# A change to a kernel

A Trainium2 kernel in raw Bass. Each change is traced through the code before it is run; then its result is given, and at the end why.

## The inputs

From the reference program:

~~~python
kernel_name = 'mk_decoder_postln_d2_seqx_r4_89a94b'
~~~

The reference program's inputs, by name, type and shape:

~~~text
x: float32 [8, 256, 512]
ctx_2048: float32 [8, 256, 512]
L0_attn_w_qkv: float32 [1536, 512]
L0_attn_w_out: float32 [512, 512]
L0_xattn_Wq: float32 [512, 512]
L0_xattn_bq: float32 [512]
L0_xattn_Wkv: float32 [512, 1024]
L0_xattn_bkv: float32 [1024]
L0_xattn_Wp: float32 [512, 512]
L0_xattn_bp: float32 [512]
L0_ffn_W0: float32 [2048, 512]
L0_ffn_bias0: float32 [2048]
L0_ffn_W1: float32 [512, 2048]
L0_ffn_bias1: float32 [512]
L1_attn_W_in: float32 [512, 1024]
L1_attn_conv_w: float32 [512, 512, 4]
L1_attn_conv_b: float32 [512]
L1_attn_W_x: float32 [512, 160]
L1_attn_W_dt: float32 [128, 512]
L1_attn_b_dt: float32 [512]
L1_attn_A_log: float32 [512, 16]
L1_attn_D: float32 [512]
L1_attn_W_out: float32 [512, 512]
L1_xattn_Wq: float32 [512, 512]
L1_xattn_Wg: float32 [512, 512]
L1_xattn_bg: float32 [512]
L1_xattn_Wkv: float32 [1024, 512]
L1_xattn_Wo: float32 [512, 512]
L1_ffn_gate: float32 [8, 512]
L1_ffn_expert_bias: float32 [8]
L1_ffn_w1: float32 [8, 256, 512]
L1_ffn_w2: float32 [8, 512, 256]
L1_ffn_w3: float32 [8, 256, 512]
L1_ffn_shared_w1: float32 [256, 512]
L1_ffn_shared_w2: float32 [512, 256]
L1_ffn_shared_w3: float32 [256, 512]
~~~

## The kernel

This version passes the check below. Parts that the changes do not touch are left out, as marked.

~~~python
from contextlib import ExitStack
import concourse.bass as bass
from concourse import mybir
F32 = mybir.dt.float32
F16 = mybir.dt.float16
BF16 = mybir.dt.bfloat16
I16 = mybir.dt.int16
U8 = mybir.dt.uint8
ALU = mybir.AluOpType
ACT = mybir.ActivationFunctionType
AX = mybir.AxisListType
P = 128
B, S, D = 8, 256, 512
T = B * S
TT = T // P
TB = S // P
# ... lines 17 to 24 left out
ONE = 1
# ... lines 26 to 108 left out
class Phase:
    def __init__(self, nc, name, side):
        self.nc, self.name, self.side = nc, name, side
        self.stack, self.scratch, self.sems = ExitStack(), ExitStack(), []
        self.late_vector = self.late_pool = self.late_sync = lambda eng: None
# ... lines 114 to 147 left out
def self_attention(nc, A, x_in, x_out):
    K, V, Y, Q = range(4)
    TURNS = 3 * KD + TB
    with Phase(nc, "sa", "left") as p:
# ... lines 152 to 160 left out
        oT_ps = p.sem("oT_ps"); oT_sb = p.sem("oT_sb"); y_done = p.sem("y_done")
        chain_s = p.sem("chain_s"); chain_n = p.sem("chain_n"); chain_y = p.sem("chain_y"); v_waited = p.sem("v_waited")
        def finish(eng):
            eng.wait_ge(stored, ONE + 16 * B)
        def shifted(v, n):
# ... lines 166 to 177 left out
            ins.then_inc(y_done, 1)
# ... lines 179 to 183 left out
        def late_sync(sp):
            sp.wait_ge(y_done, ONE + B)
            sp.dma_start(tokens(x_out, B - 1), y_out[:, :, :]).then_inc(stored, 16)
        p.finish, p.late_vector, p.late_pool, p.late_sync = finish, late_vector, late_pool, late_sync
        behind, ahead = yield p
# ... lines 189 to 235 left out
        def _(sp):
# ... lines 237 to 242 left out
            def step(n, s, post, back, after, later):
                if post:
                    sp.wait_ge(y_done, ONE + n - 1)
# ... lines 246 to 249 left out
                if post and not (isinstance(n, int) and n == B):
                    sp.wait_ge(y_done, ONE + n)
# ... lines 252 to 263 left out
        def _(pe):
            pe.wait_ge(consts, ONE + 16)
            def step(n, s, post, back, after, later):
                def scores(n, s, j):
# ... lines 268 to 270 left out
                    for at, q_at, k_at, width in ((0, 0, 0, P), (P, P, 0, S)):
                        for r in range(HQ):
                            rows = slice(r * HD, (r + 1) * HD)
# ... lines 274 to 286 left out
                def values(j):
# ... lines 288 to 291 left out
                    for to, t, part, start, stop in ((0, 0, 0, True, True), (1, 0, 1, True, False), (1, 1, 2, False, True)):
                        for r in range(HQ):
                            rows = slice(r * HD, (r + 1) * HD)
# ... lines 295 to 298 left out
                def quarter(use, i, there):
                    half = i // 2
                    if i % 2 == 0:
                        pe.wait_ge(wide_free[half], ONE + uses(n, use))
                    b = early(n, use)
                    if b is not None:
# ... lines 305 to 307 left out
                        for c in range(KD):
                            ins = pe.matmul(wide[half][:, (i % 2) * S:(i % 2 + 1) * S],
                                            ahead.w_kv[:, c, D + i * P:D + (i + 1) * P], ahead.early_c[b][:, c, :],
                                            start=(c == 0), stop=(c == KD - 1))
                        if i % 2 == 1:
                            ins.then_inc(wide_full[half], 1)
                        return
                    if not there:
                        if i % 2 == 1:
                            pe.sem_inc(wide_full[half], 1)
                            pe.sem_inc(wide_free[half], 1)
                        return
                    out = wide[half]
# ... lines 321 to 326 left out
                    else:
                        src, w = (xT[1 - s], w_qkv[2]) if use == V else (oT[1 - s], w_out)
                        for c in range(KD // 2) if i % 2 == 0 else range(KD // 2, KD):
                            ins = pe.matmul(out[:, :], src[:, c, half * P:(half + 1) * P], w[:, c, :],
                                            start=(c == 0), stop=(c == KD - 1))
                    if i % 2 == 1:
                        ins.then_inc(wide_full[half], 1)
# ... lines 334 to 369 left out
        def _(act):
# ... lines 371 to 380 left out
            def step(n, s, post, back, after, later):
                def keep(use, i):
# ... lines 383 to 388 left out
                    act.activation(out, src, ACT.Copy).then_inc(wide_free[i], 1)
# ... lines 390 to 398 left out
                for j, use in enumerate((K, V, Y, Q)):
# ... lines 400 to 411 left out
                    if back:
# ... lines 413 to 415 left out
                        act.activation(oT[s][:, j, :], oT_psum[:, :], ACT.Copy).then_inc(oT_sb, 1)
# ... lines 417 to 491 left out
def cross_projections(nc, A, x_in, keep):
    MOVES = 1 + TB * H // 8
    with Phase(nc, "xp", "right") as p:
# ... lines 495 to 537 left out
        behind, ahead = yield p
# ... lines 539 to 568 left out
        def _(sp):
            behind.late_sync(sp)
            behind.finish(sp)
# ... lines 572 to 590 left out
        def _(pe):
# ... lines 592 to 610 left out
            def half(out, t, src, w):
# ... lines 612 to 615 left out
            def step(n, s, has_move):
# ... lines 617 to 620 left out
                half(wide[2], 0, cT[s], w_kv)
# ... lines 622 to 624 left out
                half(wide[2], 1, cT[s], w_kv).then_inc(k_ps, 1)
# ... lines 626 to 639 left out
                half(wide[1], 0, xT, w_q)
                if has_move:
                    move(n - 1, 1 - s, *((1, 3) if later else (4, MOVES)))
                half(wide[1], 1, xT, w_q).then_inc(q_ps, 1)
# ... lines 644 to 666 left out
        def _(act):
            act.wait_ge(consts, ONE + 48)
            act.activation(keep.ident_b[:, :], keep.ident[:, :], ACT.Copy).then_inc(ident_b_ready, 1)
            def move_out(n, s, start, end):
                if start == 0:
                    act.wait_ge(kept, ONE + n * 32)
                for u in range(start, end):
                    act.wait_ge(moved, ONE + n * MOVES + u + 1)
                    bank = vt_ps[(n_banks(s) + u) % 2]
                    if u == 0:
                        ins = act.activation(flat(qT[:, :, :]), flat(bank[:, :, :]), ACT.Copy)
                    else:
                        t, first = (u - 1) // 2, (u - 1) % 2 * 8
                        ins = act.activation(kT[:, first:first + 8, t * P:(t + 1) * P],
                                             flat(bank[:, :, :])[0:3 * HD, :].rearrange("p (h c) -> p h c", c=P), ACT.Copy)
                    ins.then_inc(move_read, 1)
            def step(n, s, has_move):
# ... lines 684 to 688 left out
                act.activation(flat(xT[:, :, :]), flat(wide[0][:, :, :]), ACT.Copy).then_inc(xT_sb, 1)
# ... lines 690 to 693 left out
            for i in range(B):
                act.wait_ge(vt_ready, ONE + i + 1)
                act.activation(ahead.v_int[:, i * TB:(i + 1) * TB, :].rearrange("p t d -> p (t d)"),
                               vt_ps[i % 2][:, :, :].rearrange("p t d -> p (t d)"), ACT.Copy, scale=WHOLE)\
# ... lines 698 to 700 left out
        def _(v):
            behind.late_vector(v)
# ... lines 703 to 744 left out
            def rounded(i):
                v.wait_ge(v_scaled, ONE + i + 1)
                v.tensor_scalar(vT_int[:, :, i * 2 * S:(i + 1) * 2 * S], quarter(i, slice(0, KD)), ROUND, None,
# ... lines 748 to 757 left out
        def _(g):
            behind.late_pool(g)
# ... lines 760 to 784 left out
def cross_heads(nc, keep):
    with Phase(nc, "xh", "left") as p:
# ... lines 787 to 797 left out
        def load(sp, h, s):
            for a in range(3):
                rows = slice(a * HD, (a + 1) * HD)
# ... lines 801 to 807 left out
        behind, ahead = yield p
# ... lines 809 to 861 left out
        def _(pe):
# ... lines 863 to 872 left out
            def score_to_use(h, s, t, half, fresh):
                if not fresh:
                    pe.wait_ge(exp_done, ONE + h * 2 * TT + 2 * t + half - 1)
                score(sc[half], s, t, half * KEYS, KEYS).then_inc(sc_ready, 1)
# ... lines 877 to 915 left out
        def _(act):
            def body(h, s, first, last):
                for t in range(TT):
# ... lines 919 to 921 left out
                    for half in (0, 1):
                        act.wait_ge(sc_ready, ONE + h * 2 * TT + 2 * t + half + 1)
                        out, scores = prob[t % RING][:, half * KEYS:(half + 1) * KEYS], sc[half][:, :]
# ... lines 925 to 927 left out
                        act.activation(out, scores, ACT.Exp,
                                       bias=bias[t % RING][:, :], scale=scale[s][:, t:t + 1],
                                       accum_out=total[s][:, half, t:t + 1]).then_inc(exp_done, 1)
# ... lines 931 to 933 left out
        def _(v):
            def finish(h, s):
                chain = Chain(v, chain_o, 2, h)
                v.wait_ge(exp_done, ONE + (h + 1) * 2 * TT)
                chain(v.tensor_tensor(both[:, :], total[s][:, 0, :], total[s][:, 1, :], ALU.add))
                chain(v.reciprocal(inv[:, :], both[:, :]))
                chain.end()
                v.wait_ge(tile_done, ONE + (h + 1) * TT)
                v.tensor_tensor(ahead.o[:, :, bass.ds(h * HD, HD)], o[:, :, :], each(inv[:, :], HD), ALU.mult)\
                    .then_inc(o_read, 1)
            def body(h, s, first, last):
                for t in range(TT):
# ... lines 946 to 952 left out
                    if t == LAG + 1 and not first:
                        finish(h - 1, (s - 1) % SLOTS)
            heads(v, body)
            finish(H - 1, (H - 1) % SLOTS)
# ... lines 957 to 1003 left out
def cross_output(nc, A, x_in, x_out, keep):
    with Phase(nc, "xo", "right") as p:
# ... lines 1006 to 1015 left out
        xb_ready = p.sem("xb_ready"); y_done = p.sem("y_done"); chain_v = p.sem("chain_v")
# ... lines 1017 to 1034 left out
        def scaled(v, n, chain):
# ... lines 1036 to 1042 left out
            ins.then_inc(y_done, 1)
# ... lines 1044 to 1051 left out
        def store(sp, n):
            sp.wait_ge(y_done, ONE + n + 1)
            sp.dma_start(tokens(x_out, n), y_out[n % 2][:, :, :]).then_inc(stored[n % 2], 16)
        def late_sync(sp):
            store(sp, B - 1)
        p.fetch_piece, p.pieces, p.o, p.finish = fetch_piece, KD + 3, heads_out, both_stored(stored, B // 2)
        p.late_vector, p.late_pool, p.late_sync = late_vector, late_pool, late_sync
        behind, ahead = yield p
# ... lines 1060 to 1064 left out
        def _(sp):
            ahead.fetch(sp)
            for n in range(B):
                if n >= 1 and n + 1 < B:
                    sp.wait_ge(y_done, ONE + n)
# ... lines 1070 to 1112 left out
        def _(act):
            def bring(n):
# ... lines 1115 to 1117 left out
                for m in range(KD):
                    ins = act.activation(oT[n % 2][:, m, :], oT_psum[n % 2][:, m, :], ACT.Copy,
# ... lines 1120 to 1145 left out
def gelu_ffn(nc, A, x_in, x_out):
# ... lines 1147 to 1149 left out
    with Phase(nc, "gf", "left") as p:
# ... lines 1151 to 1168 left out
        y_ps = p.sem("y_ps"); y_read = p.sem("y_read"); y_done = p.sem("y_done"); chain_v = p.sem("chain_v")
# ... lines 1170 to 1189 left out
        def top(act, i):
            w, _, c = chunks[i]
            act.wait_ge(w_loaded[i % 2], ONE + 16 * (i // 2) + 16)
            act.activation(part(w, c, 0), whole[i % 2][:, :], ACT.Copy).then_inc(top_ready, 1)
# ... lines 1194 to 1199 left out
        def middle(act, i):
            w, _, c = chunks[i]
            act.wait_ge(rest_ready, ONE + i + 1)
            act.activation(part(w, c, 1), rests[i % 2], ACT.Copy).then_inc(mid_ready, 1)
# ... lines 1204 to 1209 left out
        p.finish = both_stored(stored, B // 2)
        def normalised(v, chain, n, s):
            return normalise(v, chain, y_out[:, s, :, :], y_out[:, s, :, :], ln, n).then_inc(y_done, 1)
# ... lines 1213 to 1219 left out
        def late_sync(sp):
            sp.wait_ge(y_done, ONE + B)
            sp.dma_start(tokens(x_out, B - 1), y_out[:, 1, :, :]).then_inc(stored[1], 16)
        p.late_vector, p.late_pool, p.late_sync = late_vector, late_pool, late_sync
        behind, ahead = yield p
# ... lines 1225 to 1243 left out
        def _(sp):
            behind.late_sync(sp)
            behind.finish(sp)
# ... lines 1247 to 1250 left out
            def store(pair, s):
                sp.wait_ge(y_done, ONE + pair * 2 + s + 1)
# ... lines 1253 to 1259 left out
        def _(g):
            behind.late_pool(g)
            inverse_roots(g, ln, B - 1)
        @block.tensor
        def _(pe):
# ... lines 1265 to 1269 left out
            def step(n, s, more):
# ... lines 1271 to 1283 left out
                if more:
# ... lines 1285 to 1298 left out
        def _(act):
            def turned(n):
                act.wait_ge(xT_ps, ONE + n + 1)
                act.wait_ge(hid_ps, ONE + n * HALVES)
                act.activation(flat(xT[:, :, :]), flat(xT_psum[:, :, :]), ACT.Copy).then_inc(xT_sb, 1)
            def step(n, s, more):
# ... lines 1305 to 1312 left out
                if more:
# ... lines 1314 to 1319 left out
        def _(v):
            for i in range(p.inside, len(chunks)):
                remainder(v, i)
            behind.late_vector(v)
# ... lines 1324 to 1344 left out
def state_space(nc, A, x_in, x_out, hold):
# ... lines 1346 to 1356 left out
    with Phase(nc, "ss", "right") as p:
# ... lines 1358 to 1378 left out
        y_done = p.sem("y_done"); offset_ready = p.sem("offset_ready"); chain_y = p.sem("chain_y"); waited = p.sem("waited")
# ... lines 1380 to 1394 left out
        def finish(eng):
            eng.wait_ge(stored, ONE + 16 * B)
# ... lines 1397 to 1406 left out
        def late_vector(v):
# ... lines 1408 to 1413 left out
            ins.then_inc(y_done, 1)
        def late_pool(g):
            inverse_root(g, ln, B - 1)
        def late_sync(sp):
            sp.wait_ge(y_done, ONE + B)
            sp.dma_start(tokens(x_out, B - 1), y[:, :, :]).then_inc(stored, 16)
        p.fetch, p.fetch_inputs, p.finish = fetch, fetch_inputs, finish
        p.late_vector, p.late_pool, p.late_sync = late_vector, late_pool, late_sync
        behind, ahead = yield p
# ... lines 1423 to 1476 left out
        def _(sp):
            behind.late_sync(sp)
            behind.finish(sp)
            def step(q, s, post, back, mid, front):
# ... lines 1481 to 1518 left out
                if post and not (static and n == B):
                    sp.wait_ge(y_done, ONE + n)
# ... lines 1521 to 1523 left out
        def _(pe):
            pe.wait_ge(consts, ONE + 80)
            pe.wait_ge(w_loaded, ONE + 16)
            def step(q, s, post, back, mid, front):
# ... lines 1528 to 1571 left out
                def piece(k):
# ... lines 1573 to 1578 left out
                    elif k in (2, 3, 4, 5):
                        if mid:
                            out = fill(CONV_B) if k == 2 else bank[place(s, CONV_B)]
                            half = (k - 2) // 2
                            ins = conv(out[:, half * S:(half + 1) * S], 2 + half, (0, 1) if k % 2 == 0 else (2, 3))
# ... lines 1584 to 1764 left out
        def _(act):
            act.wait_ge(consts, ONE + 80)
            act.activation(flat(a[:, :, :]), flat(a[:, :, :]), ACT.Exp).then_inc(a_exp, 1)
            def step(q, s, post, back, mid, front):
# ... lines 1769 to 1789 left out
                def copy(out, src, j):
                    act.activation(out, src, ACT.Copy).then_inc(freed[place(s, j)], 1)
# ... lines 1792 to 1806 left out
                for k in range(N):
# ... lines 1808 to 1831 left out
                    if static and n == B - 1:
# ... lines 1833 to 1835 left out
                        elif k == 2:
                            early_features(1, X_T)
                            act.activation(by_blocks(early_val)[:, :, P:], spread(ones[:, :], TB * KD), ACT.Copy)
# ... lines 1839 to 1854 left out
                    if k == 8 and mid:
# ... lines 1856 to 1858 left out
                        act.activation(dt[:, :], src[:, 0:S], ACT.Copy)
# ... lines 1860 to 1887 left out
                    if k == 13 and post and not (static and n == B):
# ... lines 1889 to 1892 left out
                        ins.then_inc(y_done, 1)
# ... lines 1894 to 1899 left out
        def _(g):
            behind.late_pool(g)
# ... lines 1902 to 1946 left out
        def _(v):
            behind.late_vector(v)
# ... lines 1949 to 1967 left out
                        if k == 0:
                            wait_read(v, q - 1 + s, 1 - s, SKIP + t)
                        else:
                            v.wait_ge(summed, ONE + TB * (c - 1) + t + 1)
                        v.wait_ge(turn_ready, ONE + TB * c + t + 1)
                        v.scalar_tensor_tensor(acc[s][:, t, :], turned[(k * TB + t) % BANKS][:, :], c_t[s][:, t, k:k + 1],
                                               acc[s][:, t, :], ALU.mult, ALU.add).then_inc(summed, 1)
                for k in range(N):
                    if back:
                        scan(k)
                    if k >= SUM_LAG:
                        if back:
                            add_up(q, s, k - SUM_LAG)
                    elif post:
                        add_up(q - 1 + s, 1 - s, N + k - SUM_LAG)
                    if k in (8, 10) and post:
                        t, j = ((0, Y0), (1, Y1))[k == 10]
                        if t == 0:
                            v.wait_ge(res_loaded, ONE + 16 * n)
                        src = wait_filled(v, q, s, j)
                        v.tensor_tensor(y[:, t, :], src[:, :], y[:, t, :], ALU.add).then_inc(freed[place(s, j)], 1)
                        wait_read(v, q, s, j)
                        v.sem_inc(v_waited, 1)
                        if not (static and n == B and t == 1):
                            seen(v, t)
                            if t == 1:
                                shifted(v, n)
                    if k == 12 and mid:
                        v.wait_ge(ln_z, ONE + n + 2)
                        later = delta[1 - s]
                        v.tensor_tensor(flat(later[:, :, :]), flat(later[:, :, :]), flat(soft[:, :, :]), ALU.add)\
                            .then_inc(delta_ready, 1)
                        v.wait_ge(delta_ready, ONE + n + 2)
                        v.tensor_tensor(flat(du[1 - s][:, :, :]), flat(later[:, :, :]), flat(u[:, :, :]), ALU.mult)\
                            .then_inc(du_ready, 1)
            run(v, step)
def linear_attention(nc, A, x_in, x_out, hold):
    SMALL = 1e-6
    with Phase(nc, "la", "left") as p:
        ln = Norm(p)
        ident = p.sb("ident", [P, P])
        mask = p.sb("mask", [P, SUMMED])
        consts = p.sem("consts"); w_loaded = p.sem("w_loaded"); kv_loaded = p.sem("kv_loaded"); ones_set = p.sem("ones_set")
        x_loaded = [p.sem(f"x_loaded{s}") for s in (0, 1)]
        c_loaded = [p.sem(f"c_loaded{s}") for s in (0, 1)]
        x_free = [p.sem(f"x_free{s}") for s in (0, 1)]
        stored = [p.sem(f"stored{s}") for s in (0, 1)]
        xT_ps = p.sem("xT_ps"); xT_sb = p.sem("xT_sb"); k_ps = p.sem("k_ps"); k_sb = p.sem("k_sb")
        v_ps = p.sem("v_ps"); v_sb = p.sem("v_sb"); q_ps = p.sem("q_ps"); q_sb = p.sem("q_sb")
        g_ps = p.sem("g_ps"); g_raw = p.sem("g_raw"); g_sb = p.sem("g_sb")
        low_ready = p.sem("low_ready"); low_exp = p.sem("low_exp")
        kv_ps = p.sem("kv_ps"); kv_sb = p.sem("kv_sb"); o_ps = p.sem("o_ps"); o_sb = p.sem("o_sb")
        oT_ps = p.sem("oT_ps"); oT_sb = p.sem("oT_sb"); y_ps = p.sem("y_ps"); y_read = p.sem("y_read"); y_done = p.sem("y_done")
        chain_v = p.sem("chain_v"); chain_y = p.sem("chain_y")
        old = flat(hold.w_conv[:, :, :, :].rearrange("p t k n -> p (t k) n"))
        w_kv = old[:, 0:2 * KD * D].rearrange("p (k n) -> p k n", k=KD)
        w_q = old[:, 2 * KD * D:3 * KD * D].rearrange("p (k n) -> p k n", k=KD)
        w_g = old[:, 3 * KD * D:4 * KD * D].rearrange("p (k n) -> p k n", k=KD)
        old = flat(hold.w_in[:, :, :])
        w_o = old[:, 0:KD * D].rearrange("p (k n) -> p k n", k=KD)
        x = [old[:, KD * D:KD * D + TB * D].rearrange("p (t d) -> p t d", t=TB)]
        cT = [old[:, KD * D + TB * D:KD * D + 2 * TB * D].rearrange("p (k s) -> p k s", k=KD)]
        b_g = hold.w_dt
        def load_c(sp, n, s):
            sp.dma_start(cT[s][:, :, :], tiled(A["ctxT"])[:, :, bass.ds(n * S, S)]).then_inc(c_loaded[s], 16)
        def load_x(sp, n, s):
            sp.dma_start(x[s][:, :, :], tokens(x_in, n)).then_inc(x_loaded[s], 16)
        def fetch(sp):
            sp.dma_start(ident[:, :], A["ident"]).then_inc(consts, 16)
            sp.dma_start(mask[:, 0:P], A["blocks"]).then_inc(consts, 16)
            sp.dma_start(mask[:, P:], A["block_sums"]).then_inc(consts, 16)
            sp.dma_start(b_g[:, :], over_partitions(A["L1_xattn_bg"], D)).then_inc(consts, 16)
            for tile, name in ((w_q, "wqT"), (w_g, "wgT"), (w_o, "woT")):
                sp.dma_start(tile, tiled(A[name])).then_inc(w_loaded, 16)
        def fetch_keys(sp):
            sp.dma_start(w_kv, tiled(A["wkvT"])).then_inc(kv_loaded, 16)
        def fetch_inputs(sp):
            load_x(sp, 0, 0)
        def late_vector(v):
            last = Chain(v, chain_y, 3, B - 1)
# ... lines 2048 to 2053 stand in the diff
            sp.wait_ge(y_done, ONE + B)
            sp.dma_start(tokens(x_out, B - 1), y_out[1][:, :, :]).then_inc(stored[1], 16)
        p.fetch, p.fetch_inputs, p.finish = fetch, fetch_inputs, both_stored(stored, B // 2)
        p.late_vector, p.late_pool, p.late_sync = late_vector, late_pool, late_sync
        p.fetch_keys, p.w_kv, p.kv_loaded = fetch_keys, w_kv, kv_loaded
        behind, ahead = yield p
        x.append(p.sb("x1", [P, TB, D]))
        cT.append(p.sb("cT1", [P, KD, S]))
        y_out = [p.sb(f"y_out{s}", [P, TB, D]) for s in (0, 1)]
        xT = p.sb("xT", [P, KD, S])
        low = p.sb("low", [P, TB * D])
        k = p.sb("k", [P, TB, D])
        val = p.sb("val", [P, TB * KD, SUMMED])
        q = p.sb("q", [P, KD, S])
        g = p.sb("g", [P, TB, D])
        kv = p.sb("kv", [P, KD, SUMMED])
        z = p.sb("z", [P, TB * H])
        o = p.sb("o", [P, TB, D])
        oT = p.sb("oT", [P, KD, S])
        y = p.sb("y", [P, TB, D])
        w = [p.ps(f"w{i}", [P, TB, D]) for i in range(3)]
        kv_psum = p.ps("kv_psum", [P, KD - 1, SUMMED])
        last_psum = p.ps("last_psum", [P, 1 + TB, SUMMED])
        block = p.block()
        def steps(eng, step):
            for n in range(EARLY):
                step(n, n % 2, n > 0, True, False)
            with eng.Fori(0, (B - EARLY) // 2) as pair:
                for s in (0, 1):
                    step(pair * 2 + EARLY + s, s, True, True, True)
            step(B, 0, True, False, False)
        @block.sync
        def _(sp):
            behind.late_sync(sp)
            behind.finish(sp)
            def load(n):
                if n < B:
                    if n >= 2:
                        sp.wait_ge(x_free[n % 2], ONE + n // 2)
                    load_x(sp, n, n % 2)
            def load_keys(n):
                if n < B:
                    if n >= EARLY + 2:
                        sp.wait_ge(v_ps, ONE + n - 1 - EARLY)
                    load_c(sp, n, n % 2)
            load(1)
            load_keys(EARLY)
            load_keys(EARLY + 1)
            for n in range(B - 1):
                load(n + 2)
                if n >= EARLY:
                    load_keys(n + 2)
                if n == B - 2:
                    ahead.fetch(sp)
                    for s in (0, 1):
                        sp.wait_ge(stored[s], ONE + 16)
                    ahead.fetch_inputs(sp)
                sp.wait_ge(y_done, ONE + n + 1)
                sp.dma_start(tokens(x_out, n), y_out[n % 2][:, :, :]).then_inc(stored[n % 2], 16)
        @block.gpsimd
        def _(gp):
            behind.late_pool(gp)
            behind.finish(gp)
            ahead.fetch_experts(gp)
            inverse_roots(gp, ln, B - 1)
        @block.tensor
        def _(pe):
            pe.wait_ge(consts, ONE + 64)
            pe.wait_ge(ones_set, ONE + 1)
            def step(n, s, has_y, back, keys):
                if keys:
                    pe.wait_ge(c_loaded[s], ONE + (n - EARLY - s) * 8 + 16)
                    pe.wait_ge(q_sb, ONE + n)
                    to_tokens(pe, w[0], cT[s], w_kv).then_inc(k_ps, 1)
                    pe.wait_ge(g_raw, ONE + n)
                    to_tokens(pe, w[1], cT[s], w_kv, at=D).then_inc(v_ps, 1)
                if isinstance(n, int) and n == 0:
                    pe.wait_ge(w_loaded, ONE + 48)
                if has_y:
                    pe.wait_ge(o_sb, ONE + n)
# ... lines 2134 to 2169 left out
        def _(act):
            def step(n, s, has_y, back, keys):
                if keys:
# ... lines 2173 to 2175 left out
                    act.activation(val[:, :, 0:P], flat(w[1][:, :, :]).rearrange("p (k d) -> p k d", d=P),
                                   ACT.Copy).then_inc(v_sb, 1)
                if has_y:
                    act.wait_ge(oT_ps, ONE + n)
                    act.activation(flat(oT[:, :, :]), flat(w[2][:, :, :]), ACT.Copy).then_inc(oT_sb, 1)
                if back:
                    act.wait_ge(xT_ps, ONE + n + 1)
                    act.activation(flat(xT[:, :, :]), flat(w[0][:, :, :]), ACT.Copy).then_inc(xT_sb, 1)
# ... lines 2184 to 2190 left out
        def _(v):
            v.memset(val[:, :, P:], 1.0).then_inc(ones_set, 1)
            behind.late_vector(v)
            v.wait_ge(consts, ONE + 64)
            def step(n, s, has_y, back, keys):
# ... lines 2196 to 2205 left out
                if has_y:
# ... lines 2207 to 2212 left out
                    if back:
                        normalise(v, last, y, y_out[1 - s], ln, n - 1).then_inc(y_done, 1)
# ... lines 2215 to 2241 left out
                                          each_head(by_heads[:, :, KD - 1, :], TB), ALU.mult))
                    v.wait_ge(g_sb, ONE + n + 1)
                    v.scalar_tensor_tensor(flat(o[:, :, :]), flat(g[:, :, :]), 1.0, flat(o[:, :, :]),
                                           ALU.add, ALU.mult).then_inc(o_sb, 1)
                    chain.end()
            steps(v, step)
def experts(nc, A, x_in, x_out):
    E = 8
    HID = 256
    KH = HID // P
    RING = 4
    with Phase(nc, "ex", "right") as p:
        ln = Norm(p)
        w1 = p.sb("w1", [P, E * KD, HID], BF16)
        w3 = p.sb("w3", [P, E * KD, HID], BF16)
        w2 = p.sb("w2", [P, E * KH, D], BF16)
        s1 = p.sb("s1", [P, KD, HID])
        s3 = p.sb("s3", [P, KD, HID])
        s2 = p.sb("s2", [P, KH, D])
        router = p.sb("router", [P, KD, E])
        bias = p.sb("bias", [P, E])
        order = p.sb("order", [P, E])
        ident = p.sb("ident", [P, P])
        x = [p.sb(f"x{s}", [P, TB, D]) for s in (0, 1)]
        consts = p.sem("consts"); s_loaded = p.sem("s_loaded"); e_loaded = p.sem("e_loaded", start=0)
        x_loaded = [p.sem(f"x_loaded{s}") for s in (0, 1)]
        res_loaded = p.sem("res_loaded")
        stored = [p.sem(f"stored{s}") for s in (0, 1)]
        xT_ps = p.sem("xT_ps"); xT_sb = p.sem("xT_sb"); r_ps = p.sem("r_ps"); r_exp = p.sem("r_exp")
        xe_ready = p.sem("xe_ready"); chosen = p.sem("chosen"); w_out = p.sem("w_out")
        w_here = [p.sem(f"w_here{i}") for i in (0, 1)]
        up_ps = p.sem("up_ps"); act_ready = p.sem("act_ready"); hid_ready = p.sem("hid_ready"); down = p.sem("down")
        w_sorted = p.sem("w_sorted"); y_read = p.sem("y_read"); y_done = p.sem("y_done"); chain_r = p.sem("chain_r"); chain_s = p.sem("chain_s"); chain_y = p.sem("chain_y")
        def load_x(sp, n, s):
            sp.dma_start(x[s][:, :, :], tokens(x_in, n)).then_inc(x_loaded[s], 16)
        def fetch_experts(g):
            for tile, name in ((w1, "w1T"), (w3, "w3T"), (w2, "w2T")):
                g.dma_start(tile[:, :, :], tiled(A[name])).then_inc(e_loaded, 16)
        def fetch(sp):
            sp.dma_start(ident[:, :], A["ident"]).then_inc(consts, 16)
            sp.dma_start(order[:, :], A["order"]).then_inc(consts, 16)
            sp.dma_start(bias[:, :], over_partitions(A["L1_ffn_expert_bias"], E)).then_inc(consts, 16)
            sp.dma_start(router[:, :, :], tiled(A["routerT"])).then_inc(consts, 16)
            for tile, name in ((s1, "s1T"), (s3, "s3T"), (s2, "s2T")):
                sp.dma_start(tile[:, :, :], tiled(A[name])).then_inc(s_loaded, 16)
        def fetch_inputs(sp):
            for s in (0, 1):
                load_x(sp, s, s)
        p.fetch, p.fetch_inputs, p.fetch_experts = fetch, fetch_inputs, fetch_experts
        behind, ahead = yield p
        y_out = [p.sb(f"y_out{s}", [P, TB, D]) for s in (0, 1)]
        xT = [p.sb(f"xT{s}", [P, KD, S]) for s in (0, 1)]
        score = p.sb("score", [P, TB, E])
        left = p.sb("left", [P, TB, E])
        same = p.sb("same", [P, TB, E])
        best = p.sb("best", [P, TB])
        pick = p.sb("pick", [P, TB, E])
        picked = p.sb("picked", [P, TB, E])
        weight = p.sb("weight", [P, TB, E])
        arrived = p.sb("arrived", [P, P, TB * E])
        everywhere = p.sb("everywhere", [P, E, S])
        res = p.sb("res", [P, TB, D])
        xeT = [p.sb(f"xeT{i}", [P, KD, S], BF16) for i in range(RING)]
        act1 = [p.sb(f"act1_{i}", [P, KH, S], BF16) for i in (0, 1)]
        hid = [p.sb(f"hid{i}", [P, KH, S], BF16) for i in (0, 1)]
        shared1 = p.sb("shared1", [P, KH, S])
        shared = p.sb("shared", [P, KH, S])
        y = p.sb("y", [P, TB, D])
        y_psum = p.ps("y_psum", [P, TB, D])
        up1 = [p.ps(f"up1_{i}", [P, KH, S]) for i in (0, 1)]
        up3 = [p.ps(f"up3_{i}", [P, KH, S]) for i in (0, 1)]
        xin = [p.ps(f"xin{i}", [P, D]) for i in range(TB)]
        w_dram = nc.dram_tensor("ex_weights", [2, E * S], F32, kind="Internal").ap()
        block = p.block()
        UPS = E + 1
        def steps(eng, step):
            with eng.Fori(0, B // 2 - 1) as pair:
                step(pair * 2, 0, True)
                step(pair * 2 + 1, 1, True)
            step(B - 2, 0, True)
# ... lines 2322 to 2329 stand in the diff
                if n >= 1:
                    for i in (0, 1):
                        sp.wait_ge(w_here[i], ONE + 16 * n)
                sp.dma_start(slot.rearrange("o (p e) -> (o p) e", p=P), flat(weight[:, :, :])).then_inc(w_out, 16)
                sp.wait_ge(w_out, ONE + 16 * (n + 1))
                if n >= 1:
                    sp.wait_ge(w_sorted, ONE + 2 * n)
                for i in (0, 1):
                    half = P * TB * E // 2
                    sp.dma_start(flat(arrived[:, i * P // 2:(i + 1) * P // 2, :]),
                                 slot[:, i * half:(i + 1) * half].to_broadcast([P, half])).then_inc(w_here[i], 16)
            def load_res(n):
                if n >= 1:
# ... lines 2343 to 2348 stand in the diff
                    load_x(sp, n + 2, n % 2)
                load_res(n)
                if n + 1 < B:
                    weights(n + 1)
                sp.wait_ge(y_done, ONE + n + 1)
                sp.dma_start(tokens(x_out, n), y_out[n % 2][:, :, :]).then_inc(stored[n % 2], 16)
            for s in (0, 1):
                sp.wait_ge(stored[s], ONE + 16 * (B // 2))
        @block.gpsimd
        def _(g):
            behind.late_pool(g)
            inverse_roots(g, ln)
            g.wait_ge(e_loaded, 48)
        @block.tensor
        def _(pe):
            pe.wait_ge(consts, ONE + 64)
            def turn_input(n, s):
                pe.wait_ge(x_loaded[s], ONE + (n - s) * 8 + 16)
                pe.wait_ge(r_exp, ONE + n)
                for t, bank in enumerate(xin):
                    for c in range(KD):
                        ins = pe.transpose(bank[:, c * P:(c + 1) * P], x[s][:, t, c * P:(c + 1) * P], ident[:, :])
                ins.then_inc(xT_ps, 1)
            def route(n, s):
                pe.wait_ge(xT_sb, ONE + n + 1)
                for t in range(TB):
                    for c in range(KD):
                        ins = pe.matmul(xin[0][:, t * E:(t + 1) * E], xT[s][:, c, t * P:(t + 1) * P], router[:, c, :],
                                        start=(c == 0), stop=(c == KD - 1))
                ins.then_inc(r_ps, 1)
            def step(n, s, more):
                pe.wait_ge(hid_ready, ONE + n * UPS)
                to_features(pe, up1[0], s1, 0, xT[s], KH)
                to_features(pe, up3[0], s3, 0, xT[s], KH).then_inc(up_ps, 1)
                def expand(e):
                    pe.wait_ge(xe_ready, ONE + n * E + e + 1)
                    if e == 0:
                        if isinstance(n, int) or s == 0:
                            pe.wait_ge(e_loaded, 48)
                    else:
                        pe.wait_ge(hid_ready, ONE + n * UPS + e)
                    j = (e + 1) % 2
                    to_features(pe, up1[j], w1[:, e * KD:(e + 1) * KD, :], 0, xeT[e % RING], KH)
                    to_features(pe, up3[j], w3[:, e * KD:(e + 1) * KD, :], 0, xeT[e % RING], KH).then_inc(up_ps, 1)
                def contract(e):
                    pe.wait_ge(hid_ready, ONE + n * UPS + e + 2)
                    if e < 0:
                        pe.wait_ge(y_read, ONE + n)
                    for t in range(TB):
                        for k in range(KH):
                            lhs, rhs = (shared, s2[:, k, :]) if e < 0 else (hid[e % 2], w2[:, e * KH + k, :])
                            ins = pe.matmul(y_psum[:, t, :], lhs[:, k, t * P:(t + 1) * P], rhs,
                                            start=(e < 0 and k == 0), stop=(e == E - 1 and k == KH - 1))
                    ins.then_inc(down, 1)
                if more:
                    turn_input(n + 1, 1 - s)
                for e in range(E):
                    expand(e)
                    if e == 0 and more:
                        route(n + 1, 1 - s)
                    contract(e - 1)
                contract(E - 1)
            turn_input(0, 0)
            route(0, 0)
            pe.wait_ge(s_loaded, ONE + 48)
            steps(pe, step)
        @block.scalar
        def _(act):
            act.wait_ge(consts, ONE + 64)
            def front(n, s):
                act.wait_ge(xT_ps, ONE + n + 1)
                for t, bank in enumerate(xin):
                    ins = act.activation(xT[s][:, :, t * P:(t + 1) * P], bank[:, :].rearrange("p (a c) -> p a c", c=P),
                                         ACT.Copy)
                ins.then_inc(xT_sb, 1)
# ... lines 2424 to 2439 stand in the diff
                act.activation(flat(shared1[:, :, :]), flat(up1[0][:, :, :]), ACT.Silu).then_inc(act_ready, 1)
                if more:
                    front(n + 1, 1 - s)
                for e in range(E):
                    act.wait_ge(up_ps, ONE + n * UPS + e + 2)
                    if e >= 2:
                        act.wait_ge(hid_ready, ONE + n * UPS + e)
                    act.activation(flat(act1[e % 2][:, :, :]), flat(up1[(e + 1) % 2][:, :, :]), ACT.Silu)\
# ... lines 2448 to 2458 stand in the diff
            v.wait_ge(consts, ONE + 64)
            def choose(n):
                chain = Chain(v, chain_r, 3 + 6, n)
                v.wait_ge(r_exp, ONE + n + 1)
                chain(v.tensor_scalar(score[:, :, :], score[:, :, :], 1.0, None, ALU.add))
                chain(v.reciprocal(score[:, :, :], score[:, :, :]))
                chain(v.tensor_tensor(left[:, :, :], score[:, :, :], spread(bias[:, :], TB), ALU.add))
                best_of(chain, pick)
                chain(v.scalar_tensor_tensor(flat(left[:, :, :]), flat(pick[:, :, :]), NEG, flat(left[:, :, :]),
                                             ALU.mult, ALU.add))
                chain.end()
            def best_of(chain, dst):
                chain(v.tensor_reduce(best[:, :], left[:, :, :], AX.X, ALU.max))
                chain(v.tensor_tensor(same[:, :, :], left[:, :, :], each(best[:, :], E), ALU.is_equal))
                chain(v.tensor_tensor(same[:, :, :], same[:, :, :], spread(order[:, :], TB), ALU.mult))
                chain(v.tensor_reduce(best[:, :], same[:, :, :], AX.X, ALU.max))
                chain(v.tensor_tensor(dst[:, :, :], same[:, :, :], each(best[:, :], E), ALU.is_equal))
            def choose_second(n):
                chain = Chain(v, chain_s, 6, n)
                best_of(chain, picked)
                chain(v.tensor_tensor(pick[:, :, :], pick[:, :, :], picked[:, :, :], ALU.add))
                v.wait_ge(w_out, ONE + 16 * n)
                v.tensor_tensor(weight[:, :, :], pick[:, :, :], score[:, :, :], ALU.mult).then_inc(chosen, 1)
                chain.end()
            def scaled(n, s, e):
                half = E // 2
                if e % half == 0:
                    v.wait_ge(w_sorted, ONE + 2 * n + e // half + 1)
                v.tensor_tensor(xeT[e % RING][:, :, :], xT[s][:, :, :], spread(everywhere[:, e, :], KD), ALU.mult)\
                    .then_inc(xe_ready, 1)
            def step(n, s, more):
                chain = Chain(v, chain_y, 3, n)
                v.wait_ge(act_ready, ONE + n * UPS + 1)
                v.wait_ge(down, ONE + n * UPS)
                v.tensor_tensor(shared[:, :, :], up3[0][:, :, :], shared1[:, :, :], ALU.mult).then_inc(hid_ready, 1)
                for e in range(E):
                    if e + 2 < E:
                        scaled(n, s, e + 2)
                    v.wait_ge(act_ready, ONE + n * UPS + e + 2)
                    v.wait_ge(down, ONE + n * UPS + e - 1) if e >= 2 else v.wait_ge(down, ONE + n * UPS)
                    v.tensor_tensor(hid[e % 2][:, :, :], up3[(e + 1) % 2][:, :, :], act1[e % 2][:, :, :],
                                    ALU.mult).then_inc(hid_ready, 1)
                    if more and e == 1:
                        choose(n + 1)
                    if more and e == 2:
                        choose_second(n + 1)
                if more:
                    v.wait_ge(xT_sb, ONE + n + 2)
                    scaled(n + 1, 1 - s, 0)
                    scaled(n + 1, 1 - s, 1)
                v.wait_ge(down, ONE + (n + 1) * UPS)
                v.wait_ge(res_loaded, ONE + 16 * (n + 1))
                chain(v.tensor_tensor(y[:, :, :], y_psum[:, :, :], res[:, :, :], ALU.add))
                v.sem_inc(y_read, 1)
                v.wait_ge(stored[s], ONE + (n - s) * 8)
                normalise(v, chain, y, y_out[s], ln, n).then_inc(y_done, 1)
                chain.end()
            choose(0)
            choose_second(0)
            behind.late_vector(v)
            v.wait_ge(xT_sb, ONE + 1)
            scaled(0, 0, 0)
            scaled(0, 0, 1)
            steps(v, step)
def decoder(nc, A, out):
    keep, hold = Phase(nc, "xa", "right"), Phase(nc, "hold", "right")
    keep.ident = keep.sb("ident", [P, P])
    keep.ident_b = keep.sb("ident_b", [P, P], BF16)
    keep.q_scale = keep.sb("q_scale", [P, TT, H])
    keep.v_scale = keep.sb("v_scale", [P, KD])
    keep.qT = nc.dram_tensor("xa_qT", [D, T], BF16, kind="Internal").ap()
    keep.kT = nc.dram_tensor("xa_kT", [H, 3 * HD, T], BF16, kind="Internal").ap()
    after = [nc.dram_tensor(f"x_after_{name}", [T, D], F32, kind="Internal").ap()
             for name in ("self_attention", "cross_attention", "gelu_ffn", "state_space", "linear_attention")]
    stages = [self_attention(nc, A, A["x"], after[0]), cross_projections(nc, A, after[0], keep), cross_heads(nc, keep),
              cross_output(nc, A, after[0], after[1], keep), gelu_ffn(nc, A, after[1], after[2]),
              state_space(nc, A, after[2], after[3], hold), linear_attention(nc, A, after[3], after[4], hold),
              experts(nc, A, after[4], out)]
    phases = [next(stages[0])]
    for i, stage in enumerate(stages):
# ... lines 2539 to 2593 left out
~~~

## The check

Each version is built for the chip and then run in the instruction-level simulator with its race detector on. The run must end, and the outputs must be finite and agree with the reference within bounds. A version can fail by a data race, a semaphore race, a deadlock, NaN or inf, wrong values, a read of memory that it has not written, or a refusal by the build. The simulator fills memory that was never written with NaN and refuses most reads of bytes that still belong to an earlier tile.

## Change 1, to the kernel above

~~~diff
--- before.py
+++ after.py
@@ -2048,6 +2048,7 @@
             last.n = 1
             normalise(v, last, y, y_out[1], ln, B - 1).then_inc(y_done, 1)
             last.end()
+            v.wait_ge(y_done, ONE + B)
         def late_pool(g):
             inverse_root(g, ln, B - 1)
         def late_sync(sp):
@@ -2322,8 +2323,6 @@
             step(B - 1, 1, False)
         @block.sync
         def _(sp):
-            behind.late_sync(sp)
-            behind.finish(sp)
             def weights(n):
                 slot = w_dram[n % 2:n % 2 + 1, :]
                 sp.wait_ge(chosen, ONE + n + 1)
@@ -2343,6 +2342,8 @@
                     sp.wait_ge(y_read, ONE + n)
                 sp.dma_start(res[:, :, :], tokens(x_in, n)).then_inc(res_loaded, 16)
             weights(0)
+            behind.late_sync(sp)
+            behind.finish(sp)
             for n in range(B):
                 if n + 2 < B:
                     sp.wait_ge(xT_ps, ONE + n + 1)
@@ -2424,16 +2425,16 @@
             def odds(n):
                 act.wait_ge(r_ps, ONE + n + 1)
                 act.activation(flat(score[:, :, :]), xin[0][:, 0:TB * E], ACT.Exp, scale=-1.0).then_inc(r_exp, 1)
-            def sort_weights(n):
+            def sort_weights(n, i):
+                half = slice(i * E // 2, (i + 1) * E // 2)
                 if not (isinstance(n, int) and n == 0):
-                    act.wait_ge(xe_ready, ONE + n * E)
-                for i in (0, 1):
-                    act.wait_ge(w_here[i], ONE + 16 * (n + 1))
+                    act.wait_ge(xe_ready, ONE + (n - 1) * E + (i + 1) * E // 2)
+                if i == 0:
+                    for j in (0, 1):
+                        act.wait_ge(w_here[j], ONE + 16 * (n + 1))
                 by_expert = arrived[:, :, :].rearrange("p q (t e) -> p e t q", e=E)
-                for i in (0, 1):
-                    half = slice(i * E // 2, (i + 1) * E // 2)
-                    act.activation(everywhere[:, half, :].rearrange("p e (t q) -> p e t q", t=TB), by_expert[:, half, :, :],
-                                   ACT.Copy).then_inc(w_sorted, 1)
+                act.activation(everywhere[:, half, :].rearrange("p e (t q) -> p e t q", t=TB), by_expert[:, half, :, :],
+                               ACT.Copy).then_inc(w_sorted, 1)
             def step(n, s, more):
                 act.wait_ge(up_ps, ONE + n * UPS + 1)
                 act.wait_ge(hid_ready, ONE + n * UPS)
@@ -2448,11 +2449,12 @@
                         .then_inc(act_ready, 1)
                     if e == 0 and more:
                         odds(n + 1)
-                    if e == E - 2 and more:
-                        sort_weights(n + 1)
+                    if e >= E - 3 and e < E - 1 and more:
+                        sort_weights(n + 1, e - (E - 3))
             front(0, 0)
             odds(0)
-            sort_weights(0)
+            for i in (0, 1):
+                sort_weights(0, i)
             steps(act, step)
         @block.vector
         def _(v):
~~~

### Trace

1. The diff, hunk by hunk.
 - `late_vector` of `linear_attention` gains `v.wait_ge(y_done, ONE + B)` on the Vector queue.
 - In `experts`, `behind.late_sync(sp)` and `behind.finish(sp)` leave the head of the sync program and land after `weights(0)`. This touches `y_done`, `stored`, `after[4]`, `w_dram` and `arrived`.
 - `sort_weights(n)` becomes `sort_weights(n, i)`, one half of `everywhere` per call. Its `xe_ready` threshold changes, and the `w_here` waits stay only under `i == 0`.
 - The callers change: e = 5 sorts half 0 and e = 6 sorts half 1, and the prologue calls both halves for n = 0.

2. Can the added wait be met? `y_done` of la gets one increment per `normalise`. The la block runs steps n = 0..8, and `normalise` needs `has_y` and `back`, so n = 1..8 less the final `step(B, ...)` with back False. That is 7. `late_vector` adds the eighth on its own `normalise(...).then_inc(y_done, 1)`, giving ONE + 8 = ONE + B. The wait stands behind that instruction on the same queue and needs only its completion. `y_done` has no other incrementer, so no second increment can meet it. It also orders Vector's later work behind the write of `y_out[1]`.

3. Does moving `late_sync` and `finish` below `weights(0)` form a cycle? `weights(0)` waits for `chosen >= ONE + 1`. On Vector, `choose(0)` and `choose_second(0)` come before `behind.late_vector(v)`. `choose(0)` needs `r_exp`, so Scalar `odds(0)`, so `r_ps`, so PE `route(0, 0)` after `turn_input(0, 0)` and `front(0, 0)`. The latter need `x_loaded[0]`, whose DMA was issued in la's block by `ahead.fetch_inputs(sp)`. Nothing in that chain waits for la's last store. `w_out` ONE + 16 comes from `weights(0)`'s own DMA. The `n >= 1` waits do not apply. The sync queue then reaches `late_sync`, which needs `y_done` ONE + 8 from Vector. `late_vector` depends on `late_pool`, which is the first thing on the Pool queue. No cycle.

4. Which accesses lost the protection of `finish`? Only those in `weights(0)`: read `weight`, write and read `w_dram` row 0, write `arrived`. None of these is `x_in`. The reads of `after[4]` that need la's stores are `load_x(n + 2)` and `load_res(n)`, both in the `for n in range(B)` loop, still below `finish`. Tokens 0 and 1 were loaded after la waited `stored[s] >= ONE + 16`. DRAM stays ordered.

5. Could `arrived` share bytes with la's `y_out`, still read by an unfinished store? la sits on the "left" side, ex on the "right". `late_vector` writes `y_out[1]`, and `late_sync` reads it, inside the ex block while ex's `score`, `pick` and `xT` are already being written by engines that never wait for `finish`. So la's `y_out` must share no bytes with those tiles, and likely none with `arrived`. `y_out[0]` comes from the same comprehension. The allocator's lines are left out, so this rests on that inference. The late store reads `y_out[1]` later than before, and no printed ex instruction writes it afterwards.

6. The dependency inside `weights(0)`: a DMA reading what an earlier DMA wrote has to wait for its completion semaphore, as the Trainium skill's page on DMA bandwidth and descriptors says. `sp.wait_ge(w_out, ONE + 16 * (n + 1))` stands between the write to `slot` and the broadcasts. Unchanged.

7. The half arithmetic: `(i + 1) * E // 2` is 4 for i = 0 and 8 for i = 1. `slice(i * E // 2, ...)` gives 0:4 and 4:8. `everywhere` is [P, 8, 256] F32, so the halves are bytes 0..4095 and 4096..8191 per partition, disjoint. The activation operands keep their earlier shapes.

8. WAR on `everywhere`, half 0. During step n Scalar calls `sort_weights(n + 1, 0)` and waits `xe_ready >= ONE + n*8 + 4`. Vector issues `scaled` in order e = 0..7 for each n (0 and 1 ahead of the step, 2..7 at e = 0..5), so the fourth increment means e = 0..3 have finished reading. For n = 0 the threshold is ONE + 4. For n = 3 it is ONE + 28 = 24 + 4. For n = 6, the last with `more`, it is ONE + 52 = 48 + 4. Reads of e = 4..7 may run at the same time, but they touch only bytes 4096 up. No overlap.

9. Half 1 waits `ONE + n*8 + 8`, all eight reads, the same value as the old code's `ONE + n' * E` with n' = n + 1. Can `scaled(n + 1, 0)` supply one of those counts early? It is issued after `scaled(n, 7)` on Vector, so no.

10. RAW on `everywhere`. `scaled(n, e)` waits at e = 0 for `w_sorted >= ONE + 2n + 1` and at e = 4 for `ONE + 2n + 2`. Scalar increments half 0 before half 1, in strict order. n = 0: ONE + 1, ONE + 2. n = 7: ONE + 15, ONE + 16. Experts 1..3 and 5..7 follow those waits on the same queue.

11. Is `arrived` covered for i = 1, which no longer waits `w_here`? The i = 0 call waits for both `w_here[0]` and `w_here[1]` at ONE + 16(n' + 1) earlier on the Scalar queue, for n' = 0 too. Could sync overwrite `arrived` between the two sorts? `weights(m)` broadcasts only after `w_sorted >= ONE + 2*m`, the completion of both halves of m - 1. That closes it. Its 16-step increments on `w_here` come after that point as well, so no wait is met by a mixed pair of DMAs.

12. Does sorting at e = 5 instead of e = 6 deadlock? Scalar, after its e = 5 Silu, has given `act_ready` up to n*9 + 7. It now needs `weights(n + 1)`, which needs `chosen` from `choose_second(n + 1)` at Vector e = 2, itself needing `act_ready` n*9 + 4. Sync in iteration n first needs `xT_ps >= ONE + n + 1`, `y_read >= ONE + n` and the previous `y_done`, all from step n - 1 or earlier. `w_sorted >= ONE + 2(n + 1)` was given by step n - 1 or the prologue. PE at e = 5 waits on nothing that Scalar has yet to do. For i = 1, `xe_ready` 8 needs Vector to begin e = 5, past `hid` of e = 4, whose `act_ready` is n*9 + 6. Available. The last step has `more` False and sorts nothing.

13. Increment totals. Prologue 2, seven steps with `more` at 2 each, total 16, as before. The `Fori` body has n = pair*2 and pair*2 + 1, so `n - 1` inside `sort_weights` is never negative.

14. Weighing. No ordering lost by the change is left open. The riskiest new access is the early Scalar write to `everywhere[:, 0:4]` while Vector still reads experts 4..7. It is closed by `act.wait_ge(xe_ready, ONE + (n - 1) * E + (i + 1) * E // 2)` together with the disjoint halves. Next comes the broadcast into `arrived` before `finish`, resting on `arrived` sharing no bytes with la's tiles. The forecast is that the version passes.

Verdict before the run: it passes the check (chance of passing: 90 in 100).

### Result

The version passed the check.

## Why change 1 passed

A near version failed with a data race:

~~~text
RaceCondition: Single-core race (core 0)
WRITE(ex_xeT0) without proper synchronization with prior op READ(la_y) which is DVE instruction #2200, but this WRITE is only synchronized with DVE instructions through #2199.
Prior Instruction I-30316 : DVE TensorScalarPtr wait:S[la_rstd_ready]>=9 out=[dt.float32@la_y_out1_set:[[1024, 128], [1, 512]]] in=[dt.float32@la_y_set:[[1024, 128], [1, 512]], dt.float32@la_moments_set:[[4, 128], [1, 1]], dt.float32@la_rstd_set:[[2, 128], [1, 1]]] op0=AluOpType.subtract reverse0=False op1=AluOpType.mult reverse1=False apply_transpose=False is_tensor_scalar_addr=False is_scalar_tensor_tensor=False is_tensor_tensor_scan=False negate_second_output=False 
[cut]
~~~

From that version to this one:

~~~diff
--- before.py
+++ after.py
@@ -2049,4 +2049,5 @@
             normalise(v, last, y, y_out[1], ln, B - 1).then_inc(y_done, 1)
             last.end()
+            v.wait_ge(y_done, ONE + B)
         def late_pool(g):
             inverse_root(g, ln, B - 1)
~~~

The weak place is the start of `experts` on Vector. `behind.late_vector(v)` ends in `normalise(v, last, y, y_out[1], ln, B - 1)`, which reads la's `y`, and soon after `scaled(0, 0, 0)` writes `xeT[0]`. The near run's message shows a conflict between `WRITE(ex_xeT0)` and `READ(la_y)`, so the two tiles share bytes. It also shows the write ordered with Vector only through #2199, one short of the reader #2200. The checker therefore did not take the shared Vector queue as that order.

In the kernel before change 1 the order came through other engines. Sync ran `late_sync`, with `sp.wait_ge(y_done, ONE + B)`, before `weights(0)`. The broadcasts raised `w_here`, Scalar sorted and raised `w_sorted`, and `scaled` waits on `w_sorted` at e = 0. With `late_sync` and `finish` moved below `weights(0)`, that chain no longer includes `y_done`.

The added `v.wait_ge(y_done, ONE + B)` restores it directly. la's steps give 7 increments and `late_vector` the eighth, so the wait is met only when the last `normalise` instruction is complete. It stands before `scaled(0, 0, 0)` on the same queue. The near version differs by this line alone.

On a chip. No chip run of this version is shown, and a pass in the simulator leaves that open.

The trace in hindsight. The forecast was right, but the decisive hazard was only partly reached. Step 2 is the useful one: it counts 7 + 1 increments and shows that the added wait can be met and orders later Vector work. It names only the write of `y_out[1]`, not the read of la's `y`.

Step 4 is false: "Only those in `weights(0)`". The write of `xeT[0]` also lost its order, which ran through `w_here` and `w_sorted`.

Step 5 rested on left-out allocator lines and considered only `y_out`; the message shows that la's `y` does share bytes with `ex_xeT0`. Step 14 ranks the write to `everywhere` as riskiest and leaves this pair out. The pass settles the doubt about `y_out[1]` for the simulator only.

To carry over. When a wait moves later on one queue, follow every semaphore chain that began behind it to the other engines, and check the first writes into the new phase's tiles against the old phase's last reads, even on one engine.
